# Convolution phase: later placement of the power-table additions, double-buffered product tiles, reordered state inputs, and a new split of prefetched weight tiles

A Trainium2 kernel in Tile, reviewed for correctness before it was run.

## The reference

~~~python
import numpy as np
import jax
import jax.numpy as jnp
def _softmax(x, axis=-1):
    return jax.nn.softmax(x, axis=axis)
def _gelu(x):
    return jax.nn.gelu(x, approximate=True)
def _silu(x):
    return jax.nn.silu(x)
def _sigmoid(x):
    return jax.nn.sigmoid(x)
def _layernorm(x, axis=-1, eps=1e-05):
    m = jnp.mean(x, axis=axis, keepdims=True)
    v = jnp.var(x, axis=axis, keepdims=True)
    return (x - m) / jnp.sqrt(v + eps)
def _scatter_add(tgt, idx, src, axis=0):
    return tgt.at[idx].add(src)
def _segment_sum(src, seg, n):
    return jax.ops.segment_sum(src, seg, n)
kernel_name = 'mk_cond_resid_d4_seqx_r4_9d0153'
def setup_inputs(seed: int=0):
    np.random.seed(seed)
    _w = jnp.asarray
    def _rec_inputs():
        import jax
        import jax.numpy as jnp
        _rk = jax.random.key(seed)
        x = -0.0003929 + 0.9999 * jax.random.normal(jax.random.fold_in(_rk, 1), (32, 64, 1024), jnp.float32)
        _lenS = 64 - jax.random.randint(jax.random.fold_in(_rk, 7), (32,), 0, max(1, 64 // 4) + 1, jnp.int32)
        _lenS2 = 64 - jax.random.randint(jax.random.fold_in(_rk, 8), (32,), 0, max(1, 64 // 4) + 1, jnp.int32)
        itok_B_78_3631 = jax.random.randint(jax.random.fold_in(_rk, 11), (32,), 78, 908, jnp.int32)
        itok_B_0_15 = jax.random.randint(jax.random.fold_in(_rk, 12), (32,), 0, 16, jnp.int32)
        itok_B_1_14 = jax.random.randint(jax.random.fold_in(_rk, 13), (32,), 1, 15, jnp.int32)
        itok_B_2_6 = jax.random.randint(jax.random.fold_in(_rk, 14), (32,), 2, 7, jnp.int32)
        return (x, itok_B_78_3631, itok_B_0_15, itok_B_1_14, itok_B_2_6)
    x, itok_B_78_3631, itok_B_0_15, itok_B_1_14, itok_B_2_6 = _rec_inputs()
    def _L0_cond_setup():
        import math
        import jax, jax.numpy as jnp
        import numpy as np
        B, H, N, L = (16, 64, 64, 1024)
        DT_MIN, DT_MAX = (0.001, 0.1)
        def _get_kernel(log_dt, C, log_A_real, A_imag, length):
            dt = jnp.exp(log_dt)
            Cc = C[..., 0] + 1j * C[..., 1]
            A = -jnp.exp(log_A_real) + 1j * A_imag
            dtA = A * dt[:, None]
            Ct = Cc * (jnp.exp(dtA) - 1.0) / A
            P = dtA[:, :, None] * jnp.arange(length, dtype=jnp.float32)
            K = 2.0 * jnp.einsum('hn,hnl->hl', Ct, jnp.exp(P)).real
            return K
        key = jax.random.key(seed)
        ks = jax.random.split(key, 5)
        u = jax.random.normal(ks[0], (B, H, L), dtype=jnp.float32)
        log_dt = jax.random.uniform(ks[1], (H,), dtype=jnp.float32) * (math.log(DT_MAX) - math.log(DT_MIN)) + math.log(DT_MIN)
        C = jax.random.normal(ks[2], (H, N, 2), dtype=jnp.float32)
        log_A_real = jnp.log(0.5 * jnp.ones((H, N), dtype=jnp.float32))
        A_imag = math.pi * jnp.broadcast_to(jnp.arange(N, dtype=jnp.float32), (H, N))
        D = jax.random.normal(ks[3], (H,), dtype=jnp.float32)
        length = jax.random.randint(ks[4], (B,), 1, L + 1, dtype=jnp.int32)
        return {'u': u, 'log_dt': log_dt, 'C': C, 'log_A_real': log_A_real, 'A_imag': A_imag, 'D': D, 'length': length}
    _L0_cond_all = _L0_cond_setup()
    _L0_cond_in = {k: v for k, v in _L0_cond_all.items() if k in ('log_dt', 'C', 'log_A_real', 'A_imag', 'D')}
    del _L0_cond_all
    def _L1_cond_setup():
        import jax, jax.numpy as jnp
        import numpy as np
        MAX_LORAS = 16
        IN, OUT = (1024, 1024)
        B, S = (8, 512)
        key = jax.random.key(seed)
        k1, k2, k3 = jax.random.split(key, 3)
        x = jax.random.normal(k1, (B, S, IN), dtype=jnp.float32)
        adapter_ids = jax.random.randint(k2, (B,), 0, MAX_LORAS)
        weight = jax.random.normal(k3, (MAX_LORAS, OUT, IN), dtype=jnp.float32) * 0.02
        return {'x': x, 'adapter_ids': adapter_ids, 'weight': weight}
    _L1_cond_all = _L1_cond_setup()
    _L1_cond_in = {k: v for k, v in _L1_cond_all.items() if k in ('weight',)}
    del _L1_cond_all
    def _L2_cond_setup():
        import jax, jax.numpy as jnp
        import numpy as np
        B, S, D_IN = (8, 512, 1024)
        A, D_OUT = (16, 1024)
        key = jax.random.key(seed)
        k1, k2, k3 = jax.random.split(key, 3)
        x = jax.random.normal(k1, (B, S, D_IN), dtype=jnp.float32)
        weight = jax.random.normal(k2, (A, D_OUT, D_IN), dtype=jnp.float32) * 0.02
        adapter_ids = jax.random.randint(k3, (B,), 0, A, dtype=jnp.int64)
        return {'x': x, 'weight': weight, 'adapter_ids': adapter_ids}
    _L2_cond_all = _L2_cond_setup()
    _L2_cond_in = {k: v for k, v in _L2_cond_all.items() if k in ('weight',)}
    del _L2_cond_all
    def _L3_cond_setup():
        import jax, jax.numpy as jnp
        import numpy as np
        B, N, H, F = (4, 128, 1024, 2752)
        L, R, RANK = (1, 16, 16)
        SCALE = 0.5
        key = jax.random.key(seed)
        ks = jax.random.split(key, 12)
        nrm = lambda k, shape, fan: jax.random.normal(k, shape, jnp.float32) * fan ** (-0.5)
        inp = {'x': jax.random.normal(ks[0], (B, N, H), jnp.float32), 'W_gate': nrm(ks[1], (F, H), H), 'W_up': nrm(ks[2], (F, H), H), 'W_down': nrm(ks[3], (H, F), F), 'A_gate': nrm(ks[4], (L, R, RANK, H), H), 'B_gate': nrm(ks[5], (L, R, F, RANK), RANK), 'A_up': nrm(ks[6], (L, R, RANK, H), H), 'B_up': nrm(ks[7], (L, R, F, RANK), RANK), 'A_down': nrm(ks[8], (L, R, RANK, F), F), 'B_down': nrm(ks[9], (L, R, H, RANK), RANK), 'lora_indices': jax.random.randint(ks[10], (B,), 0, R), 'layer_idx': 0}
        return inp
    _L3_cond_all = _L3_cond_setup()
    _L3_cond_in = {k: v for k, v in _L3_cond_all.items() if k in ('W_gate', 'W_up', 'W_down', 'A_gate', 'B_gate', 'A_up', 'B_up', 'A_down', 'B_down')}
    del _L3_cond_all
    return {'x': x, 'itok_B_78_3631': itok_B_78_3631, 'itok_B_0_15': itok_B_0_15, 'itok_B_1_14': itok_B_1_14, 'itok_B_2_6': itok_B_2_6, 'L0_cond_log_dt': _L0_cond_in['log_dt'], 'L0_cond_C': _L0_cond_in['C'], 'L0_cond_log_A_real': _L0_cond_in['log_A_real'], 'L0_cond_A_imag': _L0_cond_in['A_imag'], 'L0_cond_D': _L0_cond_in['D'], 'L1_cond_weight': _L1_cond_in['weight'], 'L2_cond_weight': _L2_cond_in['weight'], 'L3_cond_W_gate': _L3_cond_in['W_gate'], 'L3_cond_W_up': _L3_cond_in['W_up'], 'L3_cond_W_down': _L3_cond_in['W_down'], 'L3_cond_A_gate': _L3_cond_in['A_gate'], 'L3_cond_B_gate': _L3_cond_in['B_gate'], 'L3_cond_A_up': _L3_cond_in['A_up'], 'L3_cond_B_up': _L3_cond_in['B_up'], 'L3_cond_A_down': _L3_cond_in['A_down'], 'L3_cond_B_down': _L3_cond_in['B_down']}
def reference(x, itok_B_78_3631, itok_B_0_15, itok_B_1_14, itok_B_2_6, L0_cond_log_dt, L0_cond_C, L0_cond_log_A_real, L0_cond_A_imag, L0_cond_D, L1_cond_weight, L2_cond_weight, L3_cond_W_gate, L3_cond_W_up, L3_cond_W_down, L3_cond_A_gate, L3_cond_B_gate, L3_cond_A_up, L3_cond_B_up, L3_cond_A_down, L3_cond_B_down):
    import jax
    import jax.numpy as jnp
    def _L0_cond_ref(u, log_dt, C, log_A_real, A_imag, D, length):
        import math
        import jax, jax.numpy as jnp
        import numpy as np
        B, H, N, L = (16, 64, 64, 1024)
        DT_MIN, DT_MAX = (0.001, 0.1)
        def _get_kernel(log_dt, C, log_A_real, A_imag, length):
            dt = jnp.exp(log_dt)
            Cc = C[..., 0] + 1j * C[..., 1]
            A = -jnp.exp(log_A_real) + 1j * A_imag
            dtA = A * dt[:, None]
            Ct = Cc * (jnp.exp(dtA) - 1.0) / A
            P = dtA[:, :, None] * jnp.arange(length, dtype=jnp.float32)
            K = 2.0 * jnp.einsum('hn,hnl->hl', Ct, jnp.exp(P)).real
            return K
        Bq, Hq, Lq = u.shape
        K = _get_kernel(log_dt, C, log_A_real, A_imag, Lq)
        n = 2 * Lq
        kf = jnp.fft.rfft(K, n=n)
        uf = jnp.fft.rfft(u, n=n)
        y = jnp.fft.irfft(uf * kf[None], n=n)[..., :Lq]
        y = y + u * D[:, None]
        mask = (jnp.arange(Lq)[None, :] < length[:, None]).astype(u.dtype)
        return y * mask[:, None, :]
    def _L1_cond_ref(x, adapter_ids, weight):
        import jax, jax.numpy as jnp
        import numpy as np
        MAX_LORAS = 16
        IN, OUT = (1024, 1024)
        B, S = (8, 512)
        w = weight[adapter_ids]
        return jnp.einsum('bsi,boi->bso', x, w)
    def _L2_cond_ref(x, weight, adapter_ids):
        import jax, jax.numpy as jnp
        import numpy as np
        B, S, D_IN = (8, 512, 1024)
        A, D_OUT = (16, 1024)
        w = weight[adapter_ids]
        return jnp.einsum('bij,bkj->bik', x, w)
    def _L3_cond_ref(x, W_gate, W_up, W_down, A_gate, B_gate, A_up, B_up, A_down, B_down, lora_indices, layer_idx):
        import jax, jax.numpy as jnp
        import numpy as np
        B, N, H, F = (4, 128, 1024, 2752)
        L, R, RANK = (1, 16, 16)
        SCALE = 0.5
        def lora_add(base, inp, A, B):
            Ab = A[layer_idx][lora_indices]
            Bb = B[layer_idx][lora_indices]
            t = jnp.einsum('bri,bni->bnr', Ab, inp)
            return base + jnp.einsum('bor,bnr->bno', Bb, t) * SCALE
        gate = lora_add(jnp.einsum('bnh,fh->bnf', x, W_gate), x, A_gate, B_gate)
        up = lora_add(jnp.einsum('bnh,fh->bnf', x, W_up), x, A_up, B_up)
        act = jax.nn.silu(gate) * up
        down = lora_add(jnp.einsum('bnf,hf->bnh', act, W_down), act, A_down, B_down)
        return down
    x = x + _L0_cond_ref(x, L0_cond_log_dt, L0_cond_C, L0_cond_log_A_real, L0_cond_A_imag, L0_cond_D, itok_B_78_3631)
    x = x + _L1_cond_ref(x, itok_B_0_15, L1_cond_weight)
    x = x + _L2_cond_ref(x, L2_cond_weight, itok_B_1_14)
    x = x + _L3_cond_ref(x, L3_cond_W_gate, L3_cond_W_up, L3_cond_W_down, L3_cond_A_gate, L3_cond_B_gate, L3_cond_A_up, L3_cond_B_up, L3_cond_A_down, L3_cond_B_down, itok_B_2_6, 0)
    return x
_drawn_inputs = setup_inputs
def setup_inputs(seed=0):
    import zlib
    import numpy as np
    out = dict(_drawn_inputs(seed))
    spreads = {'L0_cond_log_A_real': (-0.6931471824645996, 0.2)}
    factors = {}
    for name, (base, spread) in spreads.items():
        noise = np.random.default_rng([zlib.crc32(name.encode()), seed]).standard_normal(out[name].shape)
        drawn = base * np.exp(spread * noise) if base else spread * noise
        out[name] = jnp.asarray(drawn.astype(out[name].dtype))
    for name, factor in factors.items():
        out[name] = (out[name] * factor).astype(out[name].dtype)
    return out
~~~

## The kernel before

This version passed the check below.

Parts that the change does not touch are left out, as marked.

~~~python
import math
from collections import deque
from contextlib import ExitStack
import concourse.bass as bass
import concourse.tile as tile
from concourse import mybir
from concourse._compat import with_exitstack
F32 = mybir.dt.float32
I32 = mybir.dt.int32
AF = mybir.ActivationFunctionType
ALU = mybir.AluOpType
PE = mybir.EngineType.PE
SP = mybir.EngineType.SP
DVE = mybir.EngineType.DVE
ACT = mybir.EngineType.Activation
POOL = mybir.EngineType.Pool
P = 128
B, H, L = 32, 64, 1024
NS = 64
KT = L // P
NCK = 4
BC = B // NCK
TC = BC * H
F = 2752
FM = F // (2 * P)
FH = FM * P
REST = P // 2
BLOCKS = ((0, 2), (2, 6), (6, FM))
MB = 4
MG = 2
NG = FM // MG
EARLY = 10
OWN_ENDS = 12
LATE = 5
ROTATING = 9
HA = 4
SEG = 2
TH = TC // 2
KH = KT // 2
TQ, KQ = TH // 2, KH // 2
QP = KQ * P
R = 16
S = 32
NE = 16
NP = H // 2
PAIRS = (2, 2, 4, 4, 4, 4, 4, 4, 4)
LQ = 32
NA = P // LQ
POWERS = (0, LQ, 2 * LQ, 3 * LQ, *range(1, LQ + 1), P)
NL = len(POWERS)
KROW = 2 * P
TWO_PI = 2.0 * math.pi
MAGIC = 1.5 * 2.0**23
# ... lines 54 to 58 left out
PI_IN = 3.1415925
CO_LVAL = 0
CO_SEL = CO_LVAL + NL
CO_HALF = CO_SEL + 2 * NA
CO_SIDE = CO_HALF + 1
CO_POS = CO_SIDE + 4
CO_R = CO_POS + KT
CO_OFF = CO_R + 1
CO_BM = CO_OFF + FM + 1
CO_N = CO_BM + 2 * H
# ... lines 69 to 95 left out
):
    nc = tc.nc
    cpool = ctx.enter_context(tc.tile_pool(name="cpool", bufs=1))
    xpool = ctx.enter_context(tc.tile_pool(name="xpool", bufs=2))
    wpool = ctx.enter_context(tc.tile_pool(name="wpool", bufs=ROTATING))
    psum = ctx.enter_context(
        tc.tile_pool(name="psum", bufs=8, space=bass.MemoryType.PSUM)
    )
    dpool = ctx.enter_context(
        tc.tile_pool(name="dpool", bufs=1, space=bass.MemoryType.DRAM)
    )
    def ps_tile(name):
        return psum.tile([P, 512], F32, tag="ps", name=name)
    cst = cpool.tile([P, CO_N], F32, tag="cst", name="cst")
    bmask = cst[:, CO_BM : CO_BM + 2 * H]
    def x_tile(c):
        return xpool.tile([P, KT, TC], F32, tag="x", name=f"x{c}")
# ... lines 113 to 116 left out
    epool = first.enter_context(tc.tile_pool(name="epool", bufs=1, side="right"))
    early = [epool.tile([P, L], F32, tag=f"e{i}", name=f"early{i}") for i in range(EARLY)]
# ... lines 119 to 122 left out
    cd = dpool.tile([NCK - 1, P, H // HA, HA * KT * BC], F32, tag="cd", name="cd")
    ids_sb = cpool.tile([1, 3 * B], I32, tag="ids", name="ids_sb")
# ... lines 125 to 132 left out
    def adapter_id(layer, b, last):
        with ExitStack() as after:
            if len(last) > 3 and last is loads:
                after.enter_context(tc.issue_after(last[-4]))
            return nc.values_load(
                ids_sb[0:1, layer * B + b : layer * B + b + 1],
# ... lines 139 to 142 left out
    def load_weight(e, layer, b, kt, own):
        name = f"wa{layer}_{b}_{kt}"
        wt = early.pop(0) if own else wpool.tile([P, L], F32, tag="w", name=name)
        w = (w1, w2)[layer]
        load = nc.sync.dma_start(wt, w[bass.ds(e, 1), kt].rearrange("e p f -> p (e f)"))
        return wt, load.ins
    own = {3 * i + 2 for i in range(len(early) + LATE)}
    held = {}
    def first_weights():
        rotating = [k for k in range(3 * len(own)) if k not in own][:ROTATING]
        last, at_ = [], None
        for k in sorted([*own, *rotating]):
# ... lines 155 to 160 left out
    def weights():
        k = 0
        for layer, b in (at_ for c in range(NCK) for at_ in layers(c)):
            e = None
            for kt in range(KT):
                if k in held:
                    yield held.pop(k)
                else:
                    if e is None:
# ... lines 170 to 179 left out
    def places():
        lpool = first.enter_context(tc.tile_pool(name="lpool", bufs=1, side="right"))
        for i in range(LATE):
            early.append(lpool.tile([P, L], F32, tag=f"l{i}", name=f"late{i}"))
    convolution(tc, cst, consts, xt, xf, ssm, eye, lens, xs[0], cd, ps_tile, fetch, places)
    for _ in before:
        pass
    came = {}
    later = deque()
    def fill(us):
        while later and later[0][0] <= us:
            cost, f = later.popleft()
            us -= cost
# ... lines 193 to 197 left out
    def bring(c):
# ... lines 199 to 202 left out
        for q in range(4):
            t = wpool.tile([P, n * HA, KT * BC], F32, tag="w", name=f"cv{c}_{q}")
# ... lines 205 to 210 left out
    def take(c):
        n, half = H // 4, KT * BC // 2
        for q in range(4):
            t = came.pop(q)
            for i in (0, 1):
                def add(q=q, t=t, i=i):
# ... lines 217 to 221 left out
    il = cpool.tile([P, 3 * NCK], I32, tag="il", name="il")
    nc.sync.dma_start(il, ids_lora)
    rowf = cpool.tile([P, 3 * NCK], F32, tag="rowf", name="rowf")
# ... lines 225 to 227 left out
    rows_half = cpool.tile([P, NCK, 2], I32, tag="rowh", name="rows_half")
    nc.vector.tensor_copy(rows_half.rearrange("p c t -> p (c t)"), rowf[:, NCK:])
    rows = cpool.tile([P, NCK, FM + 1], I32, tag="rows", name="rows")
# ... lines 231 to 238 left out
    ypool = [
        first.enter_context(tc.tile_pool(name="ypool", bufs=1, reuse_waits="tile"))
    ]
    def adapter(layer, b):
        c, lo = b // BC, (b % BC) * H
        acc = ps_tile(f"pa{layer}_{b}")
        for kt in range(KT):
            wt = next(stream)
            for s in range(2):
                for i in range(4):
                    nc.tensor.matmul(
                        acc[i * S : (i + 1) * S, s * 256 : (s + 1) * 256],
                        xs[c][:, kt, lo + s * S : lo + (s + 1) * S],
                        wt[:, i * 256 : (i + 1) * 256],
                        start=(kt == 0 and s == 0),
                        stop=(kt == KT - 1),
                        skip_group_check=True,
                    )
        y = ypool[0].tile([P, 512], F32, tag="t", name=f"y{layer}_{b}", bufs=1)
# ... lines 258 to 263 left out
    def rest_tile(i, name):
        wt = wpool.tile([P, KT, P], F32, tag="w", name=f"wr{i}_{name}")
        load = nc.sync.dma_start(wt.rearrange("p k f -> p (k f)"), wr[i])
        return wt, load.ins
    def rest_part(c, wt, ps, t0, t1):
        tokens = slice(t0, t1)
        for kt in range(KT):
            nc.tensor.matmul(
                ps[:, tokens],
                wt[:, kt, :],
# ... lines 274 to 282 left out
    hpool = ctx.enter_context(tc.tile_pool(name="hpool", bufs=1, reuse_waits="tile"))
    gpool = ctx.enter_context(tc.tile_pool(name="gpool", bufs=2, reuse_waits="tile"))
# ... lines 285 to 292 left out
    def b_rows(c, piece):
        t = gpool.tile([P, 4, P], F32, tag="bgu", name=f"bgu_{c}_{piece}", bufs=1)
        gather(t.rearrange("p g f -> p (g f)"), bgu, rows[:, c, piece : piece + 1])
        return t
    apool = ctx.enter_context(
        tc.tile_pool(name="apool", bufs=MB // MG, side="right", reuse_waits="tile")
# ... lines 299 to 301 left out
    qpool = [phase.enter_context(
        tc.tile_pool(name="qpool", bufs=1, side="right", reuse_waits="tile")
    )]
    sums = [dpool.tile([7, P, 4 * QP], F32, tag=f"sums{i}", name=f"sums{i}") for i in range(2 * NG)]
    parts = [dpool.tile([4, P, 3 * QP], F32, tag=f"parts{i}", name=f"parts{i}") for i in range(2 * NG)]
    cols = []
    def columns(table, c, n, name, tags=("raw", "at")):
        raw = gpool.tile([P, BC, n, R], F32, tag=tags[0], name=f"raw_{name}", bufs=1)
        for b in range(BC):
            with ExitStack() as after:
                if len(cols) > 3:
                    after.enter_context(tc.issue_after(cols[-4]))
                e = nc.values_load(
                    ids_sb[0:1, 2 * B + c * BC + b : 2 * B + c * BC + b + 1],
# ... lines 316 to 323 left out
        def in_order():
            t = gpool.tile([P, n, BC, R], F32, tag=tags[1], name=f"at_{name}", bufs=1)
            nc.scalar.copy(t, raw.rearrange("p b n r -> p n b r"))
            return t.rearrange("p n b r -> p n (b r)")
        return in_order
    FIRST, SECOND = slice(0, P // 2), slice(P // 2, P)
    tms = {}
    for name in "gu":
        tms[name] = hpool.tile([P, 2 * H], F32, tag=f"tm_{name}", name=f"tm_{name}")
    rest1 = hpool.tile([P, TC], F32, tag="rest1", name="rest1")
    rest2 = hpool.tile([P, 2, TH], F32, tag="rest2", name="rest2")
    def pair(j):
        return slice(2 * R * j, 2 * R * (j + 1))
    def low_rank(at, n, x_of, name):
        ps = ps_tile(f"pl_{name}")[:, : 2 * H]
        for i in range(n):
            x_i = x_of(i)
            for j in range(BC // 2):
                nc.tensor.matmul(
                    ps[pair(j)],
                    at[:, i, pair(j)],
# ... lines 345 to 349 left out
    def low_rank_down(at, acts, name, tv, last):
        v = gpool.tile([P, 2 * H], F32, tag="tv", name=f"tv_{name}", bufs=2)
        ps = low_rank(at, len(acts), lambda i: acts[i], name)
        nc.vector.tensor_mul(v, ps, bmask)
        if tv is not None:
            nc.vector.tensor_add(v, v, tv)
        if last:
# ... lines 357 to 360 left out
    def expand(bt, name, groups):
        banks = [ps_tile(f"pe{j}_{name}") for j in range(BC // 2)]
        n = max(at_ for _, at_ in groups) + 1
        for g, (table, at_) in enumerate(groups):
            for j, ps in enumerate(banks):
                nc.tensor.matmul(
                    ps[:, at_ * 2 * H : (at_ + 1) * 2 * H],
                    bt[pair(j), g],
# ... lines 369 to 373 left out
        lt = gpool.tile([P, 4, TC], F32, tag="lt", name=f"lt_{name}", bufs=1)
# ... lines 375 to 380 left out
        return lt, take_over
    def sides(a11, a12, a21, a22, s1, s2, s3, s4):
        nc.vector.tensor_add(s1, a21, a22)
        nc.vector.tensor_sub(s2, s1, a11)
# ... lines 385 to 404 left out
    def halves_sums(gi, g, m, wt):
        st = qpool[0].tile([P, 3, KH, P], F32, tag=f"s{m}", name=f"s_{gi}_{g}_{m}")
        return wt, st, stationary(wt, KH, st)
    def halves_sides(gi, g, m):
        name = f"{gi}_{g}_{m}"
        wt = []
        for i in (0, 1):
            pool, tag, bufs = (wpool, "w", ROTATING) if i or m else (gpool, "wx", 1)
            t = pool.tile([P, 2, KH, P], F32, tag=tag, name=f"wf{i}_{name}", bufs=bufs)
            wt.append(halves_weight(gi, g, m, i, t))
        return halves_sums(gi, g, m, wt)
    def keep_sums(gi, g, q, wts, sts):
# ... lines 417 to 424 left out
        if n == 1:
            t = gpool.tile([P, 1, 4, KQ, P], F32, tag="t", name=name, bufs=1)
        else:
            t = qpool[0].tile([P, 2, 4, KQ, P], F32, tag="kept", name=name, bufs=2)
# ... lines 429 to 437 left out
    def halves(c, gi, g, o, xb, sides0, early, also=lambda: None):
# ... lines 439 to 458 left out
        for m in range(MG):
# ... lines 460 to 475 left out
            u, v = (
                gpool.tile([P, 2 * TQ], F32, tag=f"u{i}", name=f"u{i}_{name}_{m}", bufs=1)
# ... lines 478 to 520 left out
    def quarters(c, gi, g, o, xb, _, early, also=lambda: None):
# ... lines 522 to 526 left out
        def load(js):
            bs, as_ = [], []
            for j in js:
                t = wpool.tile([P, 3, KQ, P], F32, tag="w", name=f"wb{j}_{name}")
# ... lines 531 to 533 left out
            for j in js:
                if j == 0:
                    t = gpool.tile([P, 4, KQ, P], F32, tag="wx", name=f"wa{j}_{name}", bufs=1)
                else:
                    t = wpool.tile([P, 4, KQ, P], F32, tag="w", name=f"wa{j}_{name}")
# ... lines 539 to 546 left out
        def unit(js, mid, copies=None):
# ... lines 548 to 563 left out
            t = gpool.tile([P, 4, 2 * TQ], F32, tag="t", name=f"t_{name}_{js_}", bufs=1)
            c11, c12, c21, c22 = (t[:, i, : n * TQ] for i in range(4))
            u, v = (
                gpool.tile([P, 2 * TQ], F32, tag=f"u{i}", name=f"u{i}_{name}_{js_}", bufs=1)[
# ... lines 568 to 625 left out
    def act_tile(c, gi):
        return apool.tile([P, 2, MG, TC], F32, tag="act", name=f"act_{c}_{gi}")
    def gated(c, gi, xb, sides0, between, early):
# ... lines 629 to 635 left out
        up = gpool.tile([P, 2, MG, TC], F32, tag="cu", name=f"up_{c}_{gi}", bufs=1)
        sides0 = f(c, gi, 1, up, xb, sides0, early, silu)
        act_d = apool.tile([P, MG, 4, TH], F32, tag="actd", name=f"actd_{c}_{gi}")
# ... lines 639 to 654 left out
    def rest(c):
        wts, pss = [], []
        t0 = 0 if c else TH
        def load():
# ... lines 659 to 661 left out
            wts.append(wt)
        def products():
            i = len(pss)
            ps = ps_tile(f"pr{i}_{c}")
# ... lines 666 to 703 left out
    SLOT = (0, 2, 3, 6, 4, 5, 1)
# ... lines 705 to 714 left out
    def first_moving():
        xq = quarters_of(0)
        xd = qpool[0].tile([P, 7, KH, TH], F32, tag="xd", name="xd_0")
# ... lines 718 to 724 left out
    def moving_of(c):
        xq = quarters_of(c)
        xd = qpool[0].tile([P, 7, 7, KQ, TQ], F32, tag="xd", name=f"xd_{c}")
# ... lines 728 to 755 left out
    def ffn(c, xb, sides0, others):
# ... lines 757 to 785 left out
        for block, (m0, m1) in enumerate(BLOCKS):
# ... lines 787 to 789 left out
            def down_sides(done=False):
# ... lines 791 to 797 left out
                wt = wpool.tile([P, 2, 2, SEG, P], F32, tag="w", name=f"wd_{name}")
# ... lines 799 to 801 left out
                st = gpool.tile([P, 3, SEG, P], F32, tag="s", name=f"s_{name}")
                down[h, s0] = stationary([wt[:, 0], wt[:, 1]], SEG, st)
            acts, ab = [], []
            def tables(i):
                nonlocal at
                between(i)
# ... lines 808 to 837 left out
            if block == 0:
                wl = gpool.tile([P, KH, 3, P], F32, tag="cu", name=f"wm_{c}", bufs=1)
# ... lines 840 to 842 left out
            if c == 0 and last:
                phase.close()
                qpool[0] = ctx.enter_context(
                    tc.tile_pool(name="qpool1", bufs=1, side="right", reuse_waits="tile")
# ... lines 847 to 850 left out
            if last:
                wl = gpool.tile([P, 2, 2, L // 2], F32, tag="lt", name=f"wl_{c}", bufs=1)
# ... lines 853 to 859 left out
            for h in range(KH):
# ... lines 861 to 866 left out
                for s0 in range(m0, m1, SEG):
# ... lines 868 to 880 left out
                    for j in (0, 5, 6, 4, 1, 3, 2):
# ... lines 882 to 889 left out
                        elif tail:
                            terms.insert(SEG if s0 == m0 else 0, tail)
                        for i, term in enumerate(terms):
                            nc.tensor.matmul(
                                pss[j],
                                *term,
                                start=(s0 == m0 and i == 0 and home[j] % 2 == 0),
                                stop=(end and i == len(terms) - 1 and not late),
                                skip_group_check=True,
                            )
                    for j, tail in behind:
                        nc.tensor.matmul(
                            pss[j], *tail, start=False, stop=True, skip_group_check=True
                        )
                    down_sides(h == KH - 1 and end)
                    if s0 == m0 and block == 1 and h < KH - 1:
                        other()
                    if h == 0 and s0 == m0:
                        tv = low_rank_down(at, ins, f"d{block}_{c}", tv, last)
                    if h == 1 and s0 == m0 and not last:
                        at = next_at()
                    if s0 == m0 and last and h and more_come:
                        if h < KH - 1:
                            ready = raw.popleft()()
# ... lines 914 to 916 left out
                u = gpool.tile([P, 3, TH], F32, tag="t", name=f"uo_{name}", bufs=1)
# ... lines 918 to 922 left out
                add = nc.vector.tensor_add
                nc.scalar.copy(u1, p1)
                store()
                if last and h == KH - 1 and more_come:
                    steps[KH]()
                add(u2, p6, u1)
# ... lines 929 to 938 left out
                if last:
                    kept_back.append((c, h))
                if not last and (h if c == 0 and block == 0 else h < KH - 1):
                    other()
                if last and h == 0 and more_come:
                    steps = moving_of(c + 1)
        if not more_come:
            store()
        return steps[0] if more_come else None
    tables = [columns(ag, 0, KT, "g_0"), columns(au, 0, KT, "u_0", ("cu", "lt"))]
    def begin_rest(i):
        wt, ps = rest_tile(i, "first")[0], ps_tile(f"pr{i}_first")
        rest_part(0, wt, ps, 0, TH)
        nc.scalar.copy((rest1, rest2[:, 0], rest2[:, 1])[i][:, :TH], ps[:, :TH])
        return wt
    places_ = act_tile(0, "first").rearrange("p i m t -> p i (m t)")
    other_ = apool.tile([P, MG, 4, TH], F32, tag="actd", name="actd_first")
    weight_places = [
        [
            gpool.tile([P, 2, KH, P], F32, tag="wx", name="wf0_first", bufs=1),
# ... lines 959 to 968 left out
    p1s = hpool.tile([P, MG, TH], F32, tag="p1s", name="p1s")
    banks0 = []
    def begin_products(j):
        for m in range(MG):
            if j == 0:
                banks0.append(ps_tile(f"pf0_first_{m}")[:, :TH])
            for kt in range(KH):
                nc.tensor.matmul(
                    banks0[m],
                    wfs[m][0][:, j, kt, :],
                    xs[0][:, j * KH + kt, :TH],
                    start=(j == 0 and kt == 0),
                    stop=(kt == KH - 1),
                    skip_group_check=True,
                )
            nc.scalar.copy(acts0[0][:, 0, m, :TH] if j else p1s[:, m], banks0[m])
    wr0 = begin_rest(0)
    for m in range(MG):
# ... lines 987 to 993 left out
    begin_products(0)
    ats = [in_order() for in_order in tables]
    next(layers0)
    part(2, 3)
# ... lines 998 to 1003 left out
    for m in range(MG):
        first_weight(m, 1)
    left0 = wr0, ps_tile("pr0_0")
    rest_part(0, *left0, TH, TH + TQ)
    part(3, 4)
# ... lines 1009 to 1014 left out
def convolution(tc, cst, consts, xt, xf, ssm, eye, lens, x0, cd, ps_tile, fetch, places):
    nc = tc.nc
    NG_ = len(PAIRS)
    with ExitStack() as ctx:
        ctx.enter_context(tc.manual_schedule(engines={DVE, ACT, POOL, SP}))
        g0 = ctx.enter_context(tc.tile_pool(name="g0", bufs=1))
        making = ExitStack()
        s1 = making.enter_context(tc.tile_pool(name="s1", bufs=1, side="right"))
        dram = ctx.enter_context(
            tc.tile_pool(name="kdram", bufs=1, space=bass.MemoryType.DRAM)
        )
        par = s1.tile([P, 6 * NP], F32, tag="par", name="par")
        nc.sync.dma_start(par, ssm)
        nc.sync.dma_start(cst, consts)
        units = [(g, u) for g, n in enumerate(PAIRS) for u in range(n // 2)]
        first_unit = [units.index((g, 0)) for g in range(NG_)]
        ufs, hks = {}, {}
        def load_u(g):
            for u in range(PAIRS[g] // 2):
                i = first_unit[g] + u
                ufs[i] = g0.tile([P, HA, NCK, KT * BC], F32, tag="uf", name=f"uf{i}", bufs=6)
                nc.sync.dma_start(ufs[i], xf[:, i * HA : (i + 1) * HA])
        load_u(0)
        signs = g0.tile([P, 2, P], F32, tag="eye", name="signs")
        nc.sync.dma_start(signs, eye)
        ln = g0.tile([P, B], I32, tag="len", name="ln")
        nc.sync.dma_start(ln, lens.partition_broadcast(P))
        load_u(1)
        nc.sync.dma_start(x0, xt[:, 0])
        aim, cre, cim = (par[:, i * NP : (i + 1) * NP] for i in range(2, 5))
        dskip = par[:, 5 * NP :]
        n_small = [0]
        def small():
            n_small[0] += 1
            return s1.tile([P, NP], F32, tag=f"sm{n_small[0]}", name=f"sm{n_small[0]}")
# ... lines 1050 to 1072 left out
        def exponential(v):
            n = v.shape[1]
            def new(name, dtype=F32):
                return s1.tile([P, n], dtype, tag=f"ex{name}", name=f"ex{name}")
# ... lines 1077 to 1089 left out
        zt = s1.tile([P, 2, NP, NL], F32, tag="zt", name="zt")
        sz = s1.tile([P, 2, NP, NA], F32, tag="sz", name="sz")
        turn = g0.tile([P, 2, NP, 2], F32, tag="turn", name="turn")
        taps = s1.tile([P, 2, NP, 2, NA], F32, tag="taps", name="taps")
        N0 = sum(PAIRS[:3])
        def raised(q0, q1):
            rho = s1.tile([P, NP - N0, NL], F32, tag="rho", name=f"rho{q0}")[:, : q1 - q0]
# ... lines 1097 to 1104 left out
        def turned(q0, q1):
            k, r = zt[:, 0, q0:q1], zt[:, 1, q0:q1]
            cosine(k, r, k)
            nc.scalar.activation(r, r, AF.Sin)
        def sized(q0, q1, rho):
            for i in range(2):
                tt(zt[:, i, q0:q1], zt[:, i, q0:q1], rho, ALU.mult)
        def tables(q0, q1):
            n = q1 - q0
            t = s1.tile([P, 2, NP - N0, NA], F32, tag="szt", name=f"szt{q0}")
            z = [zt[:, i, q0:q1, :NA] for i in range(2)]
            s = [v[:, q0:q1].unsqueeze(2).to_broadcast([P, n, NA]) for v in (s_re, s_im)]
            for i, (a, b, op) in enumerate(((0, 1, ALU.subtract), (1, 0, ALU.add))):
                tt(t[:, 0, :n], z[a], s[0], ALU.mult)
                tt(t[:, 1, :n], z[b], s[1], ALU.mult)
                tt(sz[:, i, q0:q1], t[:, 0, :n], t[:, 1, :n], op)
        def small_tables(q0, q1):
            n = q1 - q0
            for i in range(2):
                side = cst[:, CO_SIDE + 2 * i : CO_SIDE + 2 * i + 2]
                tt(
                    taps[:, i, q0:q1],
                    sz[:, i, q0:q1].unsqueeze(2).to_broadcast([P, n, 2, NA]),
                    side.unsqueeze(1).unsqueeze(3).to_broadcast([P, n, 2, NA]),
                    ALU.mult,
                )
# ... lines 1131 to 1134 left out
        x, y = small(), small()
        ex = exponential(par[:, 0 : 2 * NP])
        dt, ea = ex[:, :NP], ex[:, NP:]
        stt(x, ea, -1.0, dt, ALU.mult, ALU.mult)
        tt(y, aim, dt, ALU.mult)
        rho0 = raised(0, N0)
        t, em, ep, yh, u, sh, ch, w = (small() for _ in range(8))
        nc.scalar.activation(t, x, AF.Tanh, scale=0.5)
        nc.scalar.activation(rho0, rho0, AF.Exp)
        ts(yh, y, 0.5, ALU.mult)
        reduced(yh, u)
        reduced(zt[:, 1, :N0], zt[:, 0, :N0])
        nc.scalar.activation(sh, yh, AF.Sin)
        cosine(ch, yh, w)
        turned(0, N0)
        ts(em, t, -1.0, ALU.mult, 1.0, ALU.add)
        nc.vector.reciprocal(em, em)
# ... lines 1152 to 1184 left out
        nc.scalar.activation(m0, r2, AF.Sqrt)
        sized(0, N0, rho0)
        acr, neg, sg = w, t, em
        stt(acr, cr, -1.0, cr, ALU.mult, ALU.max)
# ... lines 1189 to 1208 left out
        tt(s_im, q, sg, ALU.add)
        tables(0, N0)
        kps = dram.tile([H, KROW], F32, tag="kp", name="kp")
        zero = g0.tile([P, 2, max(PAIRS), 2, B], F32, tag="t", name="zero")
        zero = zero.rearrange("p c q i b -> p (c q i b)")[:H, :P]
        nc.gpsimd.memset(zero, 0.0)
        nc.gpsimd.dma_start(kps[:, :P], zero)
        lnf = g0.tile([P, B], F32, tag="lnf", name="lnf")
        mask = g0.tile([P, NCK, KT, BC], F32, tag="mask", name="mask")
        maskf = mask.rearrange("p c k b -> p (c k b)")
        nc.gpsimd.tensor_copy(lnf, ln)
        powers = {}
        def new_powers(g, u):
            i = first_unit[g] + u
            m = s1.tile([P, 2, 2, 2, NA, LQ], F32, tag="m", name=f"m{i}")
            zs = g0.tile([P, 2, 2, P + 1], F32, tag="zs", name=f"zs{i}", bufs=6)
            powers[i] = zs
            q = sum(PAIRS[:g]) + 2 * u
            def add():
                nc.gpsimd.tensor_copy(zs[:, :, :, 0], sz[:, :, q : q + 2, 0])
                m_ = m.rearrange("p c j i a b -> p c j i (a b)")
                tt(zs[:, 0, :, 1:], m_[:, 0, :, 0], m_[:, 1, :, 1], ALU.subtract)
                tt(zs[:, 1, :, 1:], m_[:, 0, :, 1], m_[:, 1, :, 0], ALU.add)
            return m, q, add
        def products(g, u):
            m, q, add = new_powers(g, u)
            for j in range(2):
                for a in range(NA):
                    for c in range(2):
                        nc.scalar.activation(
                            m[:, c, j, :, a],
                            zt[:, :, q + j, NA : NA + LQ],
                            AF.Copy,
                            scale=sz[:, c, q + j, a : a + 1],
                        )
            return add
        def products_now(g, u):
            m, q, add = new_powers(g, u)
            for j in range(2):
                for c in range(2):
                    tt(
                        m[:, c, j],
                        zt[:, :, q + j, NA : NA + LQ].unsqueeze(2).to_broadcast([P, 2, NA, LQ]),
                        sz[:, c, q + j].unsqueeze(1).unsqueeze(3).to_broadcast([P, 2, NA, LQ]),
                        ALU.mult,
                    )
            add()
        states = {}
        def inputs(g):
            n, q0, i0 = PAIRS[g], sum(PAIRS[:g]), first_unit[g]
            ps = ps_tile(f"pk{g}")[: 2 * NA, : n * LQ].rearrange("a (q b) -> a q b", b=LQ)
            for j in range(n):
                for i in range(2):
                    nc.tensor.matmul(
                        ps[:, j],
                        taps[:, i, q0 + j].rearrange("p s a -> p (s a)"),
                        powers[i0 + j // 2][:, i, j % 2, :LQ],
                        start=(j == 0 and i == 0),
                        stop=False,
                        skip_group_check=True,
                    )
            nc.tensor.matmul(
                ps[:, :, 0],
                cst[:, CO_SEL : CO_SEL + 2 * NA],
                dskip[:, q0 : q0 + n],
                start=False,
                stop=True,
                skip_group_check=True,
            )
            ks = g0.tile([2 * NA, max(PAIRS), LQ], F32, tag="ks", name=f"ks{g}")[:, :n]
            nc.scalar.copy(ks, ps)
            kp = kps[2 * q0 : 2 * (q0 + n), P:].rearrange("(q s) (a b) -> s a q b", s=2, b=LQ)
            for s in range(2):
                nc.scalar.dma_start(kp[s], ks[s * NA : (s + 1) * NA])
            es = []
            for u in range(n // 2):
                zs = powers[i0 + u]
                ps = ps_tile(f"pt{i0 + u}").rearrange("p (j i t) -> p j i t", j=2, i=2)
                for j in range(2):
                    for i in range(2):
                        nc.tensor.matmul(
                            ps[:, j, i],
                            zs[:, i, j, :P],
                            signs[:, i],
                            start=(i == 0 and j == 0),
                            stop=True,
                            skip_group_check=True,
                        )
                e = g0.tile([P, 2, 2, P], F32, tag="e", name=f"e{i0 + u}", bufs=2)
                nc.scalar.copy(e, ps)
                es.append(e)
            xg = g0.tile([P, KT - 1, max(PAIRS), 2, B], F32, tag="xg", name=f"xg{g}", bufs=2)
            xg = xg[:, :, :n]
            states[g] = xg
            nv = (KT - 1) * B
            for j in range(n):
                ps = ps_tile(f"pv{q0 + j}")
                uf = ufs[i0 + j // 2]
                for i in range(2):
                    for side in range(2):
                        half = slice(side * NS, (side + 1) * NS)
                        nc.tensor.matmul(
                            ps[half, i * nv : (i + 1) * nv],
                            es[j // 2][:, j % 2, i, half],
                            uf[:, 2 * (j % 2) + side, :, : (KT - 1) * BC],
                            start=(i == 0),
                            stop=True,
                            skip_group_check=True,
                        )
                nc.scalar.copy(
                    xg[:, :, j].rearrange("p k i (c b) -> p (i c) k b", b=BC),
                    ps[:, : 2 * nv].rearrange("p (i k b) -> p i k b", k=KT - 1, b=BC),
                )
        def load_taps(g):
            for u in range(PAIRS[g] // 2):
                i = first_unit[g] + u
                hks[i] = g0.tile([P, HA, P], F32, tag="hk", name=f"hk{i}", bufs=3)
                nc.sync.dma_start(
                    hks[i],
                    bass.AP(
                        tensor=kps.tensor,
                        offset=kps[i * HA : i * HA + 1, 1:2].offset,
                        ap=[[1, P], [KROW, HA], [1, P]],
                    ),
                )
        def swapped(v):
            ap = [list(d) for d in v.ap]
            offset = v.offset + ap[-2][0]
            ap[-2][0] = -ap[-2][0]
            return bass.AP(tensor=v.tensor, offset=offset, ap=ap)
        def scan(g):
            n = PAIRS[g]
            xg = states[g]
            q0 = sum(PAIRS[:g])
            w = turn[:, :, q0 : q0 + n].rearrange("p c q i -> p c (q i)")
            w = w.unsqueeze(3).to_broadcast([P, 2, 2 * n, B])
            for k in range(1, KT - 1):
                t = g0.tile([P, 2, max(PAIRS), 2, B], F32, tag="t", name=f"t{g}_{k}")[:, :, :n]
# ... lines 1347 to 1356 left out
        def outputs(g):
            out = []
            for u in range(PAIRS[g] // 2):
                i_ = first_unit[g] + u
                banks = [ps_tile(f"py{i_}_{s}").rearrange("p (j t) -> p j t", j=2) for s in range(2)]
                uf, hk, zs, xg = ufs.pop(i_), hks.pop(i_), powers.pop(i_), states[g]
                for j in range(2):
                    for side in range(2):
                        nc.tensor.matmul(
                            banks[side][:, j],
                            hk[:, 2 * j + side],
                            uf[:, 2 * j + side].rearrange("p c e -> p (c e)"),
                            start=(j == 0),
                            stop=False,
                            skip_group_check=True,
                        )
                for j in range(2):
                    for i in range(2):
                        for side in range(2):
                            half = slice(side * NS, (side + 1) * NS)
                            nc.tensor.matmul(
                                banks[side][:, j].rearrange(
                                    "p (c k b) -> p c k b", c=NCK, b=BC
                                )[:, :, 1:],
                                zs[half, i, j, 1:],
                                xg[half, :, 2 * u + j, i].rearrange(
                                    "p k (c b) -> p c k b", b=BC
                                ),
                                start=False,
                                stop=(i == 1),
                                skip_group_check=True,
                            )
                out.append((i_, banks))
            return out
        def taken(i_, banks):
            ha = i_ * HA
            tmp = g0.tile([P, NCK, 2, 2, KT * BC], F32, tag="tmp", name=f"tmp{i_}", bufs=2)
# ... lines 1394 to 1408 left out
            )
        def after(g, todo):
            steps = scan(g) if 0 <= g < NG_ else iter(())
            for i, _ in enumerate(steps):
                for f in todo.pop(i, ()):
                    f()
            for i in sorted(todo):
                for f in todo[i]:
                    f()
        load_u(2)
        fetch(10)
        products_now(0, 0)
        add1 = products(1, 0)
        small_tables(0, N0)
        rho1 = raised(N0, NP)
        inputs(0)
        load_taps(0)
        add1()
        reduced(zt[:, 1, N0:], zt[:, 0, N0:])
        nc.vector.tensor_tensor(
            mask,
            lnf.rearrange("p (c b) -> p c b", c=NCK).unsqueeze(2).to_broadcast([P, NCK, KT, BC]),
            cst[:, CO_POS : CO_POS + KT].unsqueeze(1).unsqueeze(3).to_broadcast([P, NCK, KT, BC]),
            ALU.is_gt,
        )
        add20 = products(2, 0)
        inputs(1)
        load_taps(1)
        fetch(2)
        nc.scalar.activation(rho1, rho1, AF.Exp)
        turned(N0, NP)
        add21 = products(2, 1)
        after(0, {2: [add20], 5: [add21]})
        for it in range(NG_):
            done = outputs(it)
            if it + 3 == NG_:
                making.close()
                places()
            more = it + 3 < NG_
            todo = {1: [lambda: taken(*done[0])]}
            if len(done) > 1:
                todo[3] = [lambda: taken(*done[1])]
            if more and it:
                adds = [products(it + 3, u) for u in range(PAIRS[it + 3] // 2)]
            if it + 2 < NG_:
                inputs(it + 2)
            if more and not it:
                todo[2] = [lambda: sized(N0, NP, rho1), lambda: tables(N0, NP)]
                todo[4] = [lambda: small_tables(N0, NP)]
                after(1, todo)
                for u in range(PAIRS[3] // 2):
                    products(3, u)()
            elif more:
                for u, add in enumerate(adds):
                    todo.setdefault((2, 5)[u], []).append(add)
            if more:
                load_u(it + 3)
            if it or not more:
                after(it + 1, todo)
            if it + 2 < NG_:
                load_taps(it + 2)
            fetch(2 if it < 3 else 0 if it + 3 < NG_ else 99)
def _constants(np):
    p = np.arange(P)
    c = np.zeros((P, CO_N), np.float32)
    c[:, CO_LVAL : CO_LVAL + NL] = POWERS
    c[0, CO_SEL] = c[1, CO_SEL + NA] = 1.0
    c[:, CO_HALF] = 0.5 * np.pi
    side = p[:, None] // NS == np.arange(2)
    c[:, CO_SIDE : CO_SIDE + 4] = np.concatenate([side, -1.0 * side], axis=1)
    c[:, CO_POS : CO_POS + KT] = p[:, None] + P * np.arange(KT)
# ... lines 1480 to 1483 left out
def _layouts(np, v):
# ... lines 1485 to 1488 left out
    def states(a):
        return a.reshape(NP, 2, NS).transpose(1, 2, 0).reshape(P, NP)
    c = v["L0_cond_C"]
    ssm = np.concatenate(
        [
# ... lines 1494 to 1497 left out
            states(c[..., 1]),
            np.concatenate([v["L0_cond_D"].reshape(NP, 2).T, np.zeros((P - 2, NP), np.float32)]),
        ],
        axis=1,
# ... lines 1502 to 1531 left out
    ad = np.zeros((NE, len(BLOCKS), P, 2 * MB, R), np.float32)
    for i, (m0, m1) in enumerate(BLOCKS):
        n = 2 * (m1 - m0)
        ad[:, i, :, :n] = a[:, :, :, m0:m1].reshape(NE, P, n, R)
# ... lines 1536 to 1579 left out
def kernel(**inputs):
# ... lines 1581 to 1585 left out
    args = [
        nc.dram_tensor(
# ... lines 1588 to 1591 left out
    out = nc.dram_tensor("out_y", (NCK, KT, P, TC), F32, kind="ExternalOutput").ap()
# ... lines 1593 to 1601 left out
~~~

## The change

The change takes waits out of the convolution's hand-ordered engine streams. ScalarE forms the products for a group one trip ahead into a double-buffered `m`, and the VectorE additions that turn them into powers are spread over the steps of a later scan. In `inputs`, the `pt` transposes and `e` copies move ahead of the tap bank. One early weight tile is given up to pay for the second `m` buffer, and two late ones are added once the setup pool has closed.

~~~diff
--- before.py
+++ after.py
@@ -28,11 +28,11 @@
 BLOCKS = ((0, 2), (2, 6), (6, FM))
 MB = 4
 MG = 2
 NG = FM // MG
-EARLY = 10
+EARLY = 9
 OWN_ENDS = 12
-LATE = 5
+LATE = 7
 ROTATING = 9
 HA = 4
 SEG = 2
 TH = TC // 2
@@ -1219,9 +1219,9 @@
         nc.gpsimd.tensor_copy(lnf, ln)
         powers = {}
         def new_powers(g, u):
             i = first_unit[g] + u
-            m = s1.tile([P, 2, 2, 2, NA, LQ], F32, tag="m", name=f"m{i}")
+            m = s1.tile([P, 2, 2, 2, NA, LQ], F32, tag="m", name=f"m{i}", bufs=2)
             zs = g0.tile([P, 2, 2, P + 1], F32, tag="zs", name=f"zs{i}", bufs=6)
             powers[i] = zs
             q = sum(PAIRS[:g]) + 2 * u
             def add():
@@ -1255,8 +1255,25 @@
             add()
         states = {}
         def inputs(g):
             n, q0, i0 = PAIRS[g], sum(PAIRS[:g]), first_unit[g]
+            es = []
+            for u in range(n // 2):
+                zs = powers[i0 + u]
+                ps = ps_tile(f"pt{i0 + u}").rearrange("p (j i t) -> p j i t", j=2, i=2)
+                for j in range(2):
+                    for i in range(2):
+                        nc.tensor.matmul(
+                            ps[:, j, i],
+                            zs[:, i, j, :P],
+                            signs[:, i],
+                            start=(i == 0 and j == 0),
+                            stop=True,
+                            skip_group_check=True,
+                        )
+                e = g0.tile([P, 2, 2, P], F32, tag="e", name=f"e{i0 + u}", bufs=2)
+                nc.scalar.copy(e, ps)
+                es.append(e)
             ps = ps_tile(f"pk{g}")[: 2 * NA, : n * LQ].rearrange("a (q b) -> a q b", b=LQ)
             for j in range(n):
                 for i in range(2):
                     nc.tensor.matmul(
@@ -1279,25 +1296,8 @@
             nc.scalar.copy(ks, ps)
             kp = kps[2 * q0 : 2 * (q0 + n), P:].rearrange("(q s) (a b) -> s a q b", s=2, b=LQ)
             for s in range(2):
                 nc.scalar.dma_start(kp[s], ks[s * NA : (s + 1) * NA])
-            es = []
-            for u in range(n // 2):
-                zs = powers[i0 + u]
-                ps = ps_tile(f"pt{i0 + u}").rearrange("p (j i t) -> p j i t", j=2, i=2)
-                for j in range(2):
-                    for i in range(2):
-                        nc.tensor.matmul(
-                            ps[:, j, i],
-                            zs[:, i, j, :P],
-                            signs[:, i],
-                            start=(i == 0 and j == 0),
-                            stop=True,
-                            skip_group_check=True,
-                        )
-                e = g0.tile([P, 2, 2, P], F32, tag="e", name=f"e{i0 + u}", bufs=2)
-                nc.scalar.copy(e, ps)
-                es.append(e)
             xg = g0.tile([P, KT - 1, max(PAIRS), 2, B], F32, tag="xg", name=f"xg{g}", bufs=2)
             xg = xg[:, :, :n]
             states[g] = xg
             nv = (KT - 1) * B
@@ -1417,55 +1417,56 @@
                     f()
         load_u(2)
         fetch(10)
         products_now(0, 0)
-        add1 = products(1, 0)
+        adds = [products(1, 0)]
         small_tables(0, N0)
         rho1 = raised(N0, NP)
         inputs(0)
         load_taps(0)
-        add1()
+        adds.pop()()
         reduced(zt[:, 1, N0:], zt[:, 0, N0:])
         nc.vector.tensor_tensor(
             mask,
             lnf.rearrange("p (c b) -> p c b", c=NCK).unsqueeze(2).to_broadcast([P, NCK, KT, BC]),
             cst[:, CO_POS : CO_POS + KT].unsqueeze(1).unsqueeze(3).to_broadcast([P, NCK, KT, BC]),
             ALU.is_gt,
         )
-        add20 = products(2, 0)
+        adds = [products(2, 0)]
         inputs(1)
         load_taps(1)
         fetch(2)
         nc.scalar.activation(rho1, rho1, AF.Exp)
         turned(N0, NP)
-        add21 = products(2, 1)
-        after(0, {2: [add20], 5: [add21]})
+        adds.append(products(2, 1))
+        after(0, {2: [adds.pop(0)]})
         for it in range(NG_):
             done = outputs(it)
             if it + 3 == NG_:
                 making.close()
                 places()
             more = it + 3 < NG_
-            todo = {1: [lambda: taken(*done[0])]}
+            todo = {1: [], 2: [], 3: [], 4: [], 5: []}
+            todo[1 if it < 2 else 2] += [lambda: taken(*done[0])]
             if len(done) > 1:
-                todo[3] = [lambda: taken(*done[1])]
-            if more and it:
-                adds = [products(it + 3, u) for u in range(PAIRS[it + 3] // 2)]
+                todo[4] += [lambda: taken(*done[1])]
+            if it == 0:
+                todo[2] += [lambda: sized(N0, NP, rho1)]
+                todo[3] += [lambda: tables(N0, NP)]
+                todo[4] += [adds.pop()]
+                todo[5] += [lambda: small_tables(N0, NP)]
+            elif adds:
+                todo[2 if it == 1 else 1] += [adds.pop(0)]
+                todo[5 if it == 1 else 3] += [adds.pop(0)]
             if it + 2 < NG_:
                 inputs(it + 2)
+            if more and it:
+                load_u(it + 3)
+                adds = [products(it + 3, u) for u in range(PAIRS[it + 3] // 2)]
+            after(it + 1, todo)
             if more and not it:
-                todo[2] = [lambda: sized(N0, NP, rho1), lambda: tables(N0, NP)]
-                todo[4] = [lambda: small_tables(N0, NP)]
-                after(1, todo)
-                for u in range(PAIRS[3] // 2):
-                    products(3, u)()
-            elif more:
-                for u, add in enumerate(adds):
-                    todo.setdefault((2, 5)[u], []).append(add)
-            if more:
                 load_u(it + 3)
-            if it or not more:
-                after(it + 1, todo)
+                adds = [products(it + 3, u) for u in range(PAIRS[it + 3] // 2)]
             if it + 2 < NG_:
                 load_taps(it + 2)
             fetch(2 if it < 3 else 0 if it + 3 < NG_ else 99)
 def _constants(np):
~~~

## The check

The check is the build for the chip, then a run in the instruction-level simulator with its race detector on. The run must end, and the outputs must be finite and agree with the reference within bounds. The ways it can end:

A. it passes
B. a data race: two accesses to the same memory (SBUF, PSUM or DRAM) that nothing orders, a PSUM bank conflict among them
C. a semaphore race: a wait that different increments can meet, or an increment or clear that is not ordered with a wait and can change what the wait sees
D. deadlock or hang: instructions wait on each other for ever, whether the build finds the cycle, the simulator stops, or the run times out
E. NaN or inf turns up in an output or on the way
F. wrong values: finite, but they differ from the reference by more than the check allows
G. a read of memory that was never written or still holds another tile's data, or an access out of bounds
H. the build refuses the kernel: no space, an operand or instruction that the hardware rules do not allow, or a check of the builder such as low-precision accumulation
I. the chip stops the program with an error

## The review, before the run

**Least trusted: the order of `add()` against `inputs(g)` for the `zs` tiles.** `new_powers` only creates `zs`. Its writes are all inside `add`: the `nc.gpsimd.tensor_copy` of column 0 and the two `tt` calls. `inputs(g)` reads `powers[i0 + u]` for every unit of the group, first in the `pt` matmuls and then in `pk`. Dependencies follow the order in which instructions are traced, so each `add` must be called before the matching `inputs`.

- Group 0: `products_now(0, 0)` runs its `add` at once, before `inputs(0)`. Safe.
- Group 1: `adds.pop()()` comes before `inputs(1)`. Safe.
- Group 2, units 2 and 3: the old code ran both through `after(0, {2: [add20], 5: [add21]})` before the loop. The new `after(0, {2: [adds.pop(0)]})` runs only unit 2's addition, leaving unit 3's in `adds`.
- Trip `it == 0`: `todo[4] += [adds.pop()]` only queues unit 3's addition. `inputs(2)` follows immediately and emits matmuls on `powers[3]`. Only then does `after(it + 1, todo)` write `powers[3]`.

So PE reads `zs3` with no earlier write. No RAW edge can exist; the later addition is at best a WAR after the read. `inputs` has no `yield`, so its body is not deferred. `manual_schedule` does not reverse a dependency either.

The pattern repeats. At `it == 1`, the additions for units 4 and 5 enter `todo[2]` and `todo[5]`, `inputs(3)` reads both units, and `after(2, todo)` writes them afterwards. The same holds for groups 4 to 8. The old code added group `it + 3` during trip `it`, one trip before its `inputs`. The new code adds group `it + 2` in the very trip whose `inputs(it + 2)` precedes the scan.

`zs` has `bufs=6`, and `zs3` is only the fourth tile of its tag, so its slot holds no older powers. If a build reached the simulator, the bytes would be unwritten and NaN would flow through `pt3`, `e` and `xg`. The builder may instead reject a tile read before its first write, or stall because the slot comes with that write.

**`m`, `bufs=2`.** From `it == 1` on, `products(it + 3, u)` needs slots whose readers are the additions traced later in `after(it + 1, todo)`. ScalarE waits for VectorE there. The scan's inputs were copied in an earlier trip, so this alone closes no cycle.

**Prefetch counts.** Assuming `fetch(n)` advances n loads, 10 + 2 + 2 + 2 + 2 = 18 loads precede `places()` at `it == 6`. The sorted list has 13 entries for k = 0..12, four of them own, then own entries only. That uses 4 + 5 = 9 early tiles, exactly `EARLY = 9`. Safe.

**SBUF.** `m` grows from 4 KiB to 8 KiB per partition and one 4 KiB early tile goes, so the peak is unchanged. The late pool is 28 KiB; the visible `s1` tiles other than the `small()` and `ex` ones come to about 25 KiB, and those bring it to about that size. It probably fits.

**PSUM.** Moving `pt` before `pk` changes only the order of bank use. Each `ps_tile` is a full bank, and the `start` flags are unchanged. By the Trainium skill's PSUM page, a starting matmul clears bits within its own bank and quadrants, so the groups do not disturb each other.

**Loop closures.** `lambda: taken(*done[0])` runs before `done` is rebound. `adds.pop(0)` is evaluated before `adds` is reassigned. Safe.

**Late tables.** `sized`, `tables` and `small_tables(N0, NP)` run in `after(1)`, before `products(3, u)` and `inputs(3)`. Safe.

**Numerics.** No arithmetic changes.

Chances: A 4%, B 3%, C 1%, D 14%, E 17%, F 3%, G 46%, H 11%, I 1%.

Forecast: G

## The result

The version read memory that it had not written, or went out of bounds.

~~~text
RuntimeError: Attempt to read data for sbuf tensor zs3_424 (id: 83) accessed memory that's uninitialized
~~~

## The repair

A later version passed the same check. Against the failing version:

~~~diff
--- before.py
+++ after.py
@@ -1439,39 +1439,43 @@
         turned(N0, NP)
         adds.append(products(2, 1))
         after(0, {2: [adds.pop(0)]})
         for it in range(NG_):
             done = outputs(it)
             if it + 3 == NG_:
                 making.close()
                 places()
             more = it + 3 < NG_
-            todo = {1: [], 2: [], 3: [], 4: [], 5: []}
+            todo = {i: [] for i in range(1, 6)}
             todo[1 if it < 2 else 2] += [lambda: taken(*done[0])]
             if len(done) > 1:
                 todo[4] += [lambda: taken(*done[1])]
+            last = 3
             if it == 0:
                 todo[2] += [lambda: sized(N0, NP, rho1)]
                 todo[3] += [lambda: tables(N0, NP)]
                 todo[4] += [adds.pop()]
                 todo[5] += [lambda: small_tables(N0, NP)]
+                last = 5
             elif adds:
+                last = 5 if it == 1 else 3
                 todo[2 if it == 1 else 1] += [adds.pop(0)]
-                todo[5 if it == 1 else 3] += [adds.pop(0)]
+                todo[last] += [adds.pop(0)]
             if it + 2 < NG_:
-                inputs(it + 2)
-            if more and it:
+                todo[last] += [lambda: inputs(it + 2)]
+            if more:
                 load_u(it + 3)
-                adds = [products(it + 3, u) for u in range(PAIRS[it + 3] // 2)]
+                todo[last] += [
+                    lambda: adds.extend(
+                        products(it + 3, u) for u in range(PAIRS[it + 3] // 2)
+                    )
+                ]
             after(it + 1, todo)
-            if more and not it:
-                load_u(it + 3)
-                adds = [products(it + 3, u) for u in range(PAIRS[it + 3] // 2)]
             if it + 2 < NG_:
                 load_taps(it + 2)
             fetch(2 if it < 3 else 0 if it + 3 < NG_ else 99)
 def _constants(np):
     p = np.arange(P)
     c = np.zeros((P, CO_N), np.float32)
     c[:, CO_LVAL : CO_LVAL + NL] = POWERS
     c[0, CO_SEL] = c[1, CO_SEL + NA] = 1.0
     c[:, CO_HALF] = 0.5 * np.pi
~~~

## Which parts matter

Each of these was run through the same check:

- only the part of the repair at lines 1448 to 1448 (from `todo = {1: [], 2: [], 3: [], 4: [], 5: []}`) of the failing version: read memory that it had not written, or went out of bounds, as before
- only the part of the repair at lines 1452 to 1452 (from `if it == 0:`) of the failing version: read memory that it had not written, or went out of bounds, as before
- only the part of the repair at lines 1457 to 1468 (from `elif adds:`) of the failing version: passed the check

## Why

**The fault.** A `zs` tile gets its contents only when its `add` closure runs. Everything that fills it sits in `add`: `nc.gpsimd.tensor_copy(zs[:, :, :, 0], ...)` and the two `tt(zs[:, ...], ...)` calls. `products` writes only `m` and returns `add`. The first reader is `inputs(g)`, which takes `zs = powers[i0 + u]` for every unit of the group and emits matmuls on `zs[:, i, j, :P]`.

Dependencies come from the order in which the code issues instructions. A read issued before the write has no write to wait for.

**Tracing `zs3`.** `PAIRS = (2, 2, 4, ...)` gives one unit each to groups 0 and 1, and two to group 2. Unit 2 is (2, 0) and unit 3 is (2, 1), so `zs3` is the second unit of group 2.

1. Before the loop, `adds` holds the additions of units 2 and 3.
2. `after(0, {2: [adds.pop(0)]})` runs unit 2's addition only, so `zs2` is written.
3. In trip `it == 0`, `todo[4] += [adds.pop()]` queues unit 3's addition without running it.
4. `inputs(it + 2)` is called at once, as `inputs(2)`. For `u = 0` it reads `zs2`; for `u = 1` it reads `zs3`, which nothing has written.
5. Only afterwards does `after(it + 1, todo)` run the queued addition.

This matches "sbuf tensor zs3_424 ... accessed memory that's uninitialized". In code order the first reader is the `pt3` matmul. The message does not name the instruction.

By the code the same inversion returns on every later trip with an `inputs` call. In trip 1 the additions of units 4 and 5 are queued, `inputs(3)` reads both tiles, and `after(2, todo)` follows. The run stopped at `zs3`, so these later reads were not run.

**The repair.** The part at lines 1457 to 1468 passed alone, and it contains the cure. `inputs` becomes `todo[last] += [lambda: inputs(it + 2)]`, appended where the trip's last addition already stands or later.

- In trip 0, the addition is under key 4 and `inputs(2)` under key 5.
- In trip 1, the second addition and `inputs(3)` share key 5, with the addition first in the list.
- From trip 2 on, they share key 3, again with the addition first.

`after` takes keys in rising order and each list from the front, so every write is now issued before its read. This restores the order and does not merely quiet the check.

The same part also puts `products(it + 3, u)` into the queued steps through `adds.extend`, behind the current additions (in trip 0 it already came after them), and merges the two `load_u` calls. No run separates these from the move of `inputs`. Nothing about `zs3` needs `load_u` to move. Moving `products` last means the readers of the two `m` buffers are issued before new writers ask for the slots. Whether the old `products` order would have failed on its own was not run.

**Lines with no bearing.** `todo = {i: [] for i in range(1, 6)}` builds the same dictionary, and alone it failed as before. The part at line 1452, by its place the default `last = 3`, also failed alone. It is not needed: trip 0 sets `last` to 5, every later trip that uses `last` has a nonempty `adds`, and the passing part did without it. That part must therefore have carried the `last = 5` of trip 0.

**Not settled.** The text does not say whether the refusal came during the build or in the simulator.

## On a chip

Yes, by the code, if the program gets through the build: PE would multiply whatever bytes lie in the `zs3` slot, and the result would go through `e` and `xg` into the output with nothing to stop it. The Trainium skill's architecture overview says engines run in parallel and are ordered only by semaphores, and no wait for a write issued later can exist here; a chip run was not made.

## The review in hindsight

The forecast was right, and the deciding step was to list where `zs` is written (only inside `add`) and compare each `add` with its `inputs` call. "So PE reads `zs3` with no earlier write" names the very tile in the message. It was reached by following the additions group by group and noticing that `after(0, {2: [adds.pop(0)]})` now runs only one of two additions.

One flaw is real. Having found the read, the review said that in the simulator "the bytes would be unwritten and NaN would flow through `pt3`, `e` and `xg`", and otherwise offered a build rejection or a stall. Those endings are letters E, H and D; the forecast of G rests on the finding itself, a read of memory that was never written. The step from an unwritten read to a refusal of that read was left unstated.

The remark that `products` waiting on later additions "alone closes no cycle" was not tested on its own in this version, since the passing part moves those calls too. The version before, which passed, had a like wait: with one `m` buffer, the second unit's `products` was issued ahead of the first unit's addition.

## What to carry to other kernels

When writes are wrapped in closures and queued for later, find the line where each closure is called, not where it is created, and check that it comes before every reader. Tile orders a read after a write only if the write is issued first. If a change defers a producer into a list of steps, its consumers must be issued behind it, later in the same steps or after them all, as the passing part does with `inputs`. Count the first trips by hand, because a prologue that used to run all the producers may now run only some of them.
